# A change to a kernel

A Trainium2 kernel in raw Bass. Each change is traced through the code before it is run; then its result is given, and at the end why.

## The inputs

From the reference program:

~~~python
kernel_name = 'mk_prb_d4_jaxref_r8_0ba322'
~~~

The reference program's inputs, by name, type and shape:

~~~text
L0_attn_hidden_states: float32 [2, 512, 256]
L0_attn_Wq: float32 [256, 256]
L0_attn_bq: float32 [256]
L0_attn_Wk: float32 [256, 256]
L0_attn_bk: float32 [256]
L0_attn_Wv: float32 [256, 256]
L0_attn_bv: float32 [256]
L0_attn_Wo: float32 [256, 256]
L0_attn_bo: float32 [256]
L0_attn_truth_gate: float32 [1]
L0_attn_balance_gate: float32 [1]
L0_attn_order_gate: float32 [1]
L0_attn_justice_gate: float32 [1]
L0_attn_harmony_gate: float32 [1]
L0_ffn_w_gate: float32 [1024, 256]
L0_ffn_w_up: float32 [1024, 256]
L0_ffn_w_down: float32 [256, 1024]
L1_attn_Wq: float32 [256, 256]
L1_attn_Wk: float32 [256, 256]
L1_attn_Wv: float32 [256, 256]
L1_attn_Wo: float32 [256, 256]
L1_attn_Wg1: float32 [256, 16]
L1_attn_Wg2: float32 [16, 256]
L1_attn_norm_weight: float32 [256]
L1_ffn_gate_w: float32 [256, 8]
L1_ffn_w_gate: float32 [8, 256, 176]
L1_ffn_w_up: float32 [8, 256, 176]
L1_ffn_w_down: float32 [8, 176, 256]
L1_ffn_sw_gate: float32 [256, 352]
L1_ffn_sw_up: float32 [256, 352]
L1_ffn_sw_down: float32 [352, 256]
L2_attn_wq: float32 [256, 256]
L2_attn_wk: float32 [256, 64]
L2_attn_wv: float32 [256, 64]
L2_attn_wo: float32 [256, 256]
L2_ffn_router_weight: float32 [8, 256]
L2_ffn_router_bias: float32 [8]
L2_ffn_gate_up_proj: float32 [8, 256, 512]
L2_ffn_gate_up_proj_bias: float32 [8, 512]
L2_ffn_down_proj: float32 [8, 256, 256]
L2_ffn_down_proj_bias: float32 [8, 256]
L3_attn_memory: float32 [256, 128]
L3_attn_Wq: float32 [1024, 256]
L3_attn_Wk: float32 [1024, 128]
L3_attn_Wv: float32 [1024, 128]
L3_attn_Wo: float32 [256, 1024]
L3_attn_log_beta: float32 [8]
L3_attn_g_state: float32 [256]
L3_attn_b_state: float32 [256]
L3_attn_g_mem: float32 [128]
L3_attn_b_mem: float32 [128]
L3_ffn_gate_w: float32 [16, 256]
L3_ffn_expert_gate_up: float32 [16, 352, 256]
L3_ffn_expert_down: float32 [16, 256, 176]
L3_ffn_shared_gate_up: float32 [1408, 256]
L3_ffn_shared_down: float32 [256, 704]
L3_ffn_shared_gate_vec: float32 [1, 256]
~~~

## The kernel

This version passes the check below. Parts that the changes do not touch are left out, as marked.

~~~python
from contextlib import ExitStack
import concourse.bass as bass
from concourse import mybir
F32 = mybir.dt.float32
BF16 = mybir.dt.bfloat16
ALU = mybir.AluOpType
ACT = mybir.ActivationFunctionType
AX = mybir.AxisListType
P = 128
D = 256
KD = D // P
AREA = 17800
WAREA = 6144
B, S = 2, 512
TOK = B * S
NT = TOK // P
TPS = S // P
H, HD = 16, 16
# ... lines 19 to 25 left out
TOPK = (0, 2, 2, 4)
CHUNKS = (8, 14, 16, 28)
LN_EPS = 1e-5
MASKED = -1e30
# ... lines 30 to 35 stand in the diff
    with ExitStack() as ctx:
        def sb(name, shape, dt=F32):
            return ctx.enter_context(nc.sbuf_tensor(name, shape, dt))
        area = sb("area", [P, AREA])
        taken = {0: 0, 1: 0, 3: 0}
        warea = sb("warea", [P, WAREA])
        wtaken = {0: 0, 3: 0}
        def part(layer, shape, area=area, taken=taken, AREA=AREA):
            size = 1
            for k in shape[1:]:
                size *= k
            at = taken[layer]
            taken[layer] = at + size
            assert at + size <= AREA
            names = "abcd"[:len(shape) - 1]
            return area[:, at:at + size].rearrange(f"p ({' '.join(names)}) -> p {' '.join(names)}",
                                                   **dict(zip(names, shape[1:])))
        def wpart(layer, shape):
            return part(layer, shape, warea, wtaken, WAREA)
        def sem(name):
            return ctx.enter_context(nc.semaphore(name))
        bank = [ctx.enter_context(nc.psum_tensor(f"bank{i}", [P, 512], F32)) for i in range(8)]
        ident = sb("ident", [P, P])
# ... lines 59 to 63 left out
        wqkv = [wpart(0, [P, KD, 768]), wpart(0, [P, KD, 768]), sb("wqkv2", [P, KD, 576])]
        wo = [sb(f"wo{n}", [P, KD, D]) for n in range(3)]
# ... lines 66 to 68 left out
        router = [None, sb("router1", [P, KD, 8]), sb("router2", [P, KD, 8]), sb("router3", [P, KD, NE])]
        rbias = sb("rbias", [P, 8])
        dbias = sb("dbias", [8, D])
        gu_bias = sb("gu_bias", [P, CHUNKS[2], 2])
# ... lines 73 to 78 left out
        wg1 = sb("wg1", [P, KD, HD])
# ... lines 80 to 82 left out
        xnT = sb("xnT", [P, KD, TOK])
# ... lines 84 to 90 left out
        qT = part(0, [P, B * NG, S])
        kT = part(0, [P, B * NG, S])
        v = part(0, [P, B * H + 2, TPS, VW])
        taken[1] = taken[0]
        kdT = part(0, [P, B * NG, S])
        raw = part(0, [P, B * H + 2, TPS, VW])
        ao = sb("ao", [P, NT, D])
        aoT = sb("aoT", [P, KD, TOK])
# ... lines 99 to 116 left out
        phase_done = sem("phase_done")
        loaded = [sem(f"weights{n}_loaded") for n in range(4)]
        x_loaded = sem("x_loaded")
        phases = {}
        def barrier(eng):
            n = phases[eng.engine] = phases.get(eng.engine, 0) + 1
            eng.drain().then_inc(phase_done, 1)
            eng.wait_ge(phase_done, 4 * n)
        def mm(o, l, r, start=True, stop=True):
            return nc.tensor.matmul(o, l, r, start=start, stop=stop)
        def total(n):
            pairs = CHUNKS[n] // 2
            t = {"stats_ready": 1, "rstd_ready": 1, "xn_ready": NT, "xn_T": NT, "xnT_ready": NT}
            for k in ("qk_ready", "v_ready", "qk_tok", "qk_T", "qk_copied", "v_copied", "ao_T", "aoT_ready",
                      "o_ready", "o_added"):
# ... lines 132 to 148 left out
        LS = {k: sem(k) for k in total(0)}
        AT = [{k: sum(total(m)[k] for m in range(n)) for k in total(0)} for n in range(4)]
        def vector_norm(dve, n):
# ... lines 152 to 160 left out
            for t in range(NT):
                dve.wait_ge(s["xn_T"], at["xn_T"] + t + 1)
                dve.tensor_copy(xnT[:, :, t * P:(t + 1) * P],
                                bank[t % 2][:, 0:D].rearrange("p (k t) -> p k t", k=KD)).then_inc(s["xnT_ready"], 1)
# ... lines 165 to 174 left out
        def scalar_norm(act, n):
            s, at = LS, AT[n]
            act.wait_ge(s["rstd_ready"], at["rstd_ready"] + 1)
            for t in range(NT):
                if t >= 2:
                    act.wait_ge(s["xn_T"], at["xn_T"] + t - 1)
                act.activation(xn[:, t % 2, :], x[:, t, :], ACT.Identity, bias=nmr[:, t:t + 1],
                               scale=rstd[:, t:t + 1]).then_inc(s["xn_ready"], 1)
        def tensor_norm(pe, n):
            s, at = LS, AT[n]
            for t in range(NT):
# ... lines 186 to 188 left out
                for k in range(KD):
                    last = nc.tensor.transpose(bank[t % 2][:, k * P:(k + 1) * P], xn[:, t % 2, k * P:(k + 1) * P],
                                               ident[:])
# ... lines 192 to 195 left out
        def v_of(t, first=0, count=H):
# ... lines 197 to 308 left out
        silu_tanh = sem("silu_tanh")
# ... lines 310 to 323 left out
        def tensor_out_product(pe, n, t):
            s, at = LS, AT[n]
            pe.wait_ge(s["aoT_ready"], at["aoT_ready"] + t + 1)
            if t >= 2:
                pe.wait_ge(s["o_added"], at["o_added"] + t - 1)
            for k in range(KD):
                last = mm(bank[2 + t % 2][:, 0:D], aoT[:, k, t * P:(t + 1) * P], wo[n][:, k, :], k == 0, k == KD - 1)
            last.then_inc(s["o_ready"], 1)
        def scalar_out(act, n):
            s, at = LS, AT[n]
            for t in range(NT):
                act.wait_ge(s["ao_T"], at["ao_T"] + t + 1)
                act.activation(aoT[:, :, t * P:(t + 1) * P], bank[t % 2][:, 0:D].rearrange("p (k t) -> p k t", k=KD),
                               ACT.Copy).then_inc(s["aoT_ready"], 1)
        def vector_out(dve, n):
# ... lines 339 to 342 left out
            for t in range(NT):
                dve.wait_ge(s["o_ready"], at["o_ready"] + t + 1)
                dve.tensor_tensor(x[:, t, :], x[:, t, :], bank[2 + t % 2][:, 0:D], ALU.add).then_inc(s["o_added"], 1)
# ... lines 346 to 364 left out
        AS = {k: sem(k) for k in ("qm_ready", "score_ready", "diff_ready", "bias_ready", "expP_ready",
# ... lines 366 to 377 left out
        def head_credits(eng, n, names):
            if n == 0:
                for k in names:
                    eng.drain().then_inc(AS[k], CREDIT[k])
        def tensor_heads(pe, n):
            s, at = AS, HEADS_AT[n]
            head_credits(pe, n, ("score_ready", "diff_ready", "turned"))
            def score(bg, i, u):
# ... lines 386 to 397 left out
                if n == 0:
                    pe.wait_ge(s["diff_read"], at["diff_read"] + i * U + u + 1)
                    pe.wait_ge(s["mean_read"], at["mean_read"] + i * U + u + 1)
                    mm(bank[FB + u % 2][:], q, kdT[:, bass.ds(bg, 1), :]).then_inc(s["diff_ready"], 1)
# ... lines 402 to 426 left out
            end = B * H // 2
# ... lines 428 to 440 left out
        def scalar_heads(act, n):
            s, at = AS, HEADS_AT[n]
            head_credits(act, n, ("expP_ready", "diff_read"))
            def body(bg, hp, i):
                for u in range(U):
# ... lines 446 to 456 left out
                    if n == 0:
                        act.wait_ge(s["mean_read"], at["mean_read"] + i * U + u + 3)
                        act.activation(bank[FB + u % 2][:, 0:S - 1], bank[FB + u % 2][:, 0:S - 1], ACT.Abs,
                                       accum_out=sum_diff_all[row]).then_inc(s["diff_read"], 1)
            head_loops(act, body)
        def vector_heads(dve, n):
# ... lines 463 to 515 left out
            end = B * H // 2
# ... lines 517 to 530 left out
        lnz_ready = sem("lnz_ready")
        kn_ready = sem("kn_ready")
        row_ready = sem("row_ready")
        fac_ready = sem("fac_ready")
        gate_exp = sem("gate_exp")
        gates_ready = sem("gates_ready")
        order_ready = sem("order_ready")
# ... lines 538 to 624 left out
        L1 = {k: sem(f"lin_{k}") for k in ("g1_ready", "g1_copied", "qx_ready", "qx_used", "sc_ready", "sc_masked",
                                            "own_ready", "own_read", "st_ready", "st_done", "gate_ready", "gate_th",
                                            "gate_read", "ms_ready", "ms_root")}
        def tensor_linear(pe):
# ... lines 629 to 634 left out
            for t in range(NT):
                first = t % TPS == 0
# ... lines 637 to 639 left out
                mm(bank[7][:, 0:D], g1T[:, ts], wg2[:]).then_inc(s["gate_ready"], 1)
                for g in range(NG):
# ... lines 642 to 647 left out
                    last.then_inc(s["sc_ready"], 1)
# ... lines 649 to 666 left out
        def scalar_linear(act):
            s = L1
            for c in range(2):
                act.wait_ge(s["g1_ready"], c + 1)
                act.activation(g1T[:, c * 512:(c + 1) * 512], bank[c][0:HD, :], ACT.Copy).then_inc(s["g1_copied"], 1)
# ... lines 672 to 676 left out
        def vector_linear(dve):
            s = L1
            for t in range(NT):
                first = t % TPS == 0
                ts = slice(t * P, (t + 1) * P)
                for g in range(NG):
                    if t:
                        dve.wait_ge(s["sc_ready"], (t - 1) * NG + g + 1)
# ... lines 685 to 689 left out
                for g in range(NG):
                    dve.wait_ge(s["sc_ready"], t * NG + g + 1)
# ... lines 692 to 839 left out
        def sync_ffn(sp, n, first, count):
            s, at = LS, AT[n]
            base = sum(CHUNKS[:n])
            with sp.Fori(first, first + count) as p:
                sp.wait_ge(s["guA_used"], at["guA_used"] + p + 1)
                sp.dma_start(wgu[0][:], a["gu"][bass.ds(p * 2 + base, 1), :, :].rearrange("a p n -> (a p) n")).then_inc(s["guA_loaded"], 16)
                if n:
                    sp.dma_start(sel[0][:], a[f"sel{n}"][bass.ds(p * 2, 1), :, :].rearrange("a p n -> (a p) n")).then_inc(s["guA_loaded"], 16)
                sp.wait_ge(s["guB_used"], at["guB_used"] + p + 1)
                sp.dma_start(wgu[1][:], a["gu"][bass.ds(p * 2 + base + 1, 1), :, :].rearrange("a p n -> (a p) n")).then_inc(s["guB_loaded"], 16)
                if n:
                    sp.dma_start(sel[1][:], a[f"sel{n}"][bass.ds(p * 2 + 1, 1), :, :].rearrange("a p n -> (a p) n")).then_inc(s["guB_loaded"], 16)
                sp.wait_ge(s["down_used"], at["down_used"] + p + 1)
                sp.dma_start(wd[:], a["down"][bass.ds(p * 2 + base, 2), :, :].rearrange("a p n -> p a n")).then_inc(s["down_loaded"], 16)
# ... lines 854 to 868 left out
        def tensor_gate_up(pe, n, p, u):
            s, at = LS, AT[n]
            half, c = u // 2, u % 2
            if half == 0:
                inc = 32 if n else 16
                pe.wait_ge(s["guB_loaded" if c else "guA_loaded"], at["guA_loaded"] + p * inc + inc)
            ts = slice(half * 512, half * 512 + 512)
            pe.wait_ge(s["gate_used"], at["gate_used"] + p * 4 + u + lag(n))
            for k in range(KD):
                last = mm(gate_bank(n, u)[:], wgu[c][:, k * P:(k + 1) * P], xnT[:, k, ts], k == 0, k == KD - 1)
            last.then_inc(s["gate_ready"], 1)
            pe.wait_ge(s["up_used"], at["up_used"] + p * 4 + u + lag(n))
            for k in range(KD):
                last = mm(up_bank(n, u)[:], wgu[c][:, (2 + k) * P:(3 + k) * P], xnT[:, k, ts], k == 0, k == KD - 1)
            last.then_inc(s["up_ready"], 1)
            if n:
                pe.wait_ge(s["comb_used"], at["comb_used"] + p * 4 + u + lag(n))
                mm(comb_bank(n, u)[:], sel[c][:], combT[:, ts]).then_inc(s["comb_ready"], 1)
            if half == 1:
                pe.drain().then_inc(s["guB_used" if c else "guA_used"], 1)
        def tensor_down(pe, n, p, half, q):
            s, at = LS, AT[n]
            if half == 0 and q == 0:
                pe.wait_ge(s["down_loaded"], at["down_loaded"] + p * 16 + 16)
            pe.wait_ge(s["h_ready"], at["h_ready"] + p * 4 + 2 * half + 2)
            pe.wait_ge(s["part_added"], at["part_added"] + p * 4 + 2 * half + q + lag(n))
            for r in range(2):
                t = 2 * q + r
                for c in range(2):
                    last = mm(part_bank(n, q)[:, r * D:(r + 1) * D], hT[:, 2 * half + c, t * P:(t + 1) * P], wd[:, c, :],
                              c == 0, c == 1)
            last.then_inc(s["part_ready"], 1)
            if half == 1 and q == 1:
                pe.drain().then_inc(s["down_used"], 1)
        def tensor_ffn(pe, n):
# ... lines 904 to 914 left out
            with pe.Fori(1, CHUNKS[n] // 2) as p:
# ... lines 916 to 918 left out
            down_1(CHUNKS[n] // 2 - 1)
        def scalar_unit(act, n, p, u):
            s, at = LS, AT[n]
            if n == 2:
                act.wait_ge(s["gate_clipped"], at["gate_clipped"] + p * 4 + u + 1)
                act.activation(th[:, u % 2, :], gl[:, u % 2, :], ACT.Tanh, scale=0.5 * 1.702).then_inc(s["tanh_ready"], 1)
            else:
                act.wait_ge(s["gate_ready"], at["gate_ready"] + p * 4 + u + 1)
                act.activation(th[:, u % 2, :], gate_bank(n, u)[:], ACT.Tanh, scale=0.5).then_inc(s["tanh_ready"], 1)
        def scalar_ffn(act, n):
            with act.Fori(0, CHUNKS[n] // 2) as p:
# ... lines 930 to 936 left out
        def vector_clip(dve, p, u):
            s, at = LS, AT[2]
            dve.wait_ge(s["gate_ready"], at["gate_ready"] + p * 4 + u + 1)
            dve.tensor_scalar(gl[:, u % 2, :], gate_bank(2, u)[:], gu_bias[:, bass.ds(p * 2 + u % 2, 1), 0:1], 7.0,
                              ALU.add, ALU.min).then_inc(s["gate_clipped"], 1)
            dve.drain().then_inc(s["gate_used"], 1)
        def vector_unit(dve, n, p, u):
            s, at = LS, AT[n]
            i, h = u % 2, hT[:, u, :]
            if n == 2:
                dve.wait_ge(s["up_ready"], at["up_ready"] + p * 4 + u + 1)
                dve.tensor_scalar(up[:, i, :], up_bank(n, u)[:], gu_bias[:, bass.ds(p * 2 + u % 2, 1), 1:2], 8.0,
                                  ALU.add, ALU.min).then_inc(s["up_used"], 1)
                dve.wait_ge(s["tanh_ready"], at["tanh_ready"] + p * 4 + u + 1)
                dve.scalar_tensor_tensor(gl[:, i, :], th[:, i, :], 1.0, gl[:, i, :], ALU.add, ALU.mult)
                dve.drain()
                dve.scalar_tensor_tensor(gl[:, i, :], up[:, i, :], -6.0, gl[:, i, :], ALU.max, ALU.mult)
                dve.drain()
            else:
                dve.wait_ge(s["tanh_ready"], at["tanh_ready"] + p * 4 + u + 1)
                dve.scalar_tensor_tensor(gl[:, i, :], th[:, i, :], 1.0, gate_bank(n, u)[:], ALU.add, ALU.mult
                                         ).then_inc(s["gate_used"], 1)
                dve.drain()
                dve.wait_ge(s["up_ready"], at["up_ready"] + p * 4 + u + 1)
                if n == 0:
                    dve.scalar_tensor_tensor(h, gl[:, i, :], 0.5, up_bank(n, u)[:], ALU.mult, ALU.mult
                                             ).then_inc(s["up_used"], 1)
                else:
                    dve.tensor_tensor(gl[:, i, :], gl[:, i, :], up_bank(n, u)[:], ALU.mult).then_inc(s["up_used"], 1)
                    dve.drain()
            if n:
                dve.wait_ge(s["comb_ready"], at["comb_ready"] + p * 4 + u + 1)
                dve.tensor_tensor(h, gl[:, i, :], comb_bank(n, u)[:], ALU.mult).then_inc(s["comb_used"], 1)
            dve.drain().then_inc(s["h_ready"], 1)
        def vector_add(dve, n, p, half, q):
            s, at = LS, AT[n]
            dve.wait_ge(s["part_ready"], at["part_ready"] + p * 4 + 2 * half + q + 1)
            t = half * TPS + 2 * q
            dve.tensor_tensor(x[:, t:t + 2, :], x[:, t:t + 2, :],
                              part_bank(n, q)[:].rearrange("p (t n) -> p t n", n=D), ALU.add).then_inc(s["part_added"], 1)
        def vector_ffn(dve, n):
            pairs = CHUNKS[n] // 2
            def unit(p, u, then=None):
                if n == 2 and then:
                    vector_clip(dve, *then)
                vector_unit(dve, n, p, u)
            def rest(p, after):
                unit(p, 1, (p, 2))
                unit(p, 2, (p, 3))
                for q in range(2):
                    vector_add(dve, n, p, 0, q)
                unit(p, 3, after)
            def add_1(p):
                for q in range(2):
                    vector_add(dve, n, p, 1, q)
# ... lines 992 to 997 left out
            with dve.Fori(1, pairs - 1) as p:
# ... lines 999 to 1005 left out
        bias2_ready = sem("bias2_ready")
        bias2_added = sem("bias2_added")
        def tensor_bias2(pe):
            for t in range(NT):
# ... lines 1010 to 1012 left out
                mm(bank[t % 2][:, 0:D], cf[:, (t % 4) * P:(t % 4 + 1) * P], dbias[:]).then_inc(bias2_ready, 1)
# ... lines 1014 to 1018 left out
        wq3 = wpart(3, [P, KD, H3 * HD3])
        wk3 = wpart(3, [P, H3 * HD3])
        wv3 = wpart(3, [P, H3 * HD3])
        wo3 = wpart(3, [P, H3, D])
        mem = sb("mem", [P, 2, P])
        memT = sb("memT", [P, MEM])
        aff = sb("aff", [P, 6])
        lbeta = sb("lbeta", [P, H3])
        st3 = sb("st3", [P, NT + 2, 6])
# ... lines 1028 to 1051 stand in the diff
            act.drain().then_inc(N3["norm1"], 1)
            act.activation(lbeta[:], lbeta[:], ACT.Exp)
            act.drain().then_inc(N3["beta"], 1)
            act.wait_ge(N3["rstd"], 1)
            for t in range(NT):
                act.activation(xn3[:, t, :], xn3[:, t, :], ACT.Identity, bias=nm3[:, t:t + 1], scale=rs3[:, t:t + 1]
                               ).then_inc(N3["normed"], 1)
            for m in range(2):
                act.activation(mem[:, m, :], mem[:, m, :], ACT.Identity, bias=nm3[:, NT + m:NT + m + 1],
                               scale=rs3[:, NT + m:NT + m + 1]).then_inc(N3["normed"], 1)
        def vector_norm3(dve):
            dve.wait_ge(N3["norm1"], 1)
            for t in range(NT):
                dve.bn_stats(st3[:, t, :], xn3[:, t, :])
# ... lines 1066 to 1070 left out
            dve.drain().then_inc(N3["stats"], 1)
            dve.wait_ge(N3["beta"], 1)
            dve.tensor_scalar(lbeta[:], lbeta[:], 0.5, None, ALU.mult)
            dve.drain()
            for t in range(NT):
                dve.wait_ge(N3["turned"], t + 1)
                for k in range(KD):
                    dve.tensor_scalar(aoT[:, k, t * P:(t + 1) * P], bank[t % 2][:, k * P:(k + 1) * P],
                                      aff[:, k:k + 1], aff[:, 2 + k:3 + k], ALU.mult, ALU.add)
                dve.drain().then_inc(N3["copied"], 1)
            dve.wait_ge(N3["turned"], NT + 1)
            dve.tensor_scalar(memT[:], bank[2][:, 0:MEM], aff[:, 4:5], aff[:, 5:6], ALU.mult, ALU.add)
            dve.drain().then_inc(N3["copied"], 1)
            for h in range(H3):
                dve.wait_ge(N3["kv_ready"], h + 1)
                dve.tensor_scalar(K3[:, h, :], bank[4 + h % 2][:, 0:MEM], lbeta[:, h:h + 1], None, ALU.mult
                                  ).then_inc(N3["kv_copied"], 1)
            for c in range(4):
                dve.wait_ge(N3["kv_ready"], H3 + c + 1)
                dve.tensor_copy(V3[:, c // 2, (c % 2) * 512:(c % 2 + 1) * 512], bank[4 + c % 2][:]
                                ).then_inc(N3["kv_copied"], 1)
        def pool_norm3(pool):
            pool.wait_ge(N3["stats"], 1)
# ... lines 1094 to 1100 left out
            pool.drain().then_inc(N3["rstd"], 1)
        def tensor_norm3(pe):
            for t in range(NT):
                pe.wait_ge(N3["normed"], t + 1)
                if t >= 2:
                    pe.wait_ge(N3["copied"], t - 1)
                for k in range(KD):
                    last = nc.tensor.transpose(bank[t % 2][:, k * P:(k + 1) * P], xn3[:, t, k * P:(k + 1) * P], ident[:])
                last.then_inc(N3["turned"], 1)
            pe.wait_ge(N3["normed"], NT + 2)
            for m in range(2):
                last = nc.tensor.transpose(bank[2][:, m * P:(m + 1) * P], mem[:, m, :], ident[:])
            last.then_inc(N3["turned"], 1)
            pe.wait_ge(N3["copied"], NT + 1)
            for h in range(H3):
                if h >= 2:
                    pe.wait_ge(N3["kv_copied"], h - 1)
                mm(bank[4 + h % 2][:, 0:MEM], wk3[:, h * HD3:(h + 1) * HD3], memT[:]).then_inc(N3["kv_ready"], 1)
            for c in range(4):
# ... lines 1120 to 1245 stand in the diff
             (bqkv, "bqkv"), (wo[0], "wo0"), (bo, "bo")],
            [(rope, "rope"), (wqkv[1], "wqkv1"), (wo[1], "wo1"), (router[1], "router1"), (lower, "lower"),
             (decay, "decay"), (decay_q, "decay_q"), (decay_k, "decay_k"), (lam_chunk, "lam_chunk"),
             (own_block, "own_block"), (wg1, "wg1"), (wg2, "wg2"), (norm_w, "norm_w")],
            [(causal, "causal"), (wqkv[2], "wqkv2"), (wo[2], "wo2"), (router[2], "router2"), (rbias, "rbias"),
             (dbias, "dbias"), (gu_bias, "gu_bias")],
            [(wq3, "wq3"), (wk3, "wk3"), (wv3, "wv3"), (wo3, "wo3"), (mem, "mem"), (aff, "aff"), (lbeta, "lbeta"),
             (router[3], "router3")],
        ]
        for n in range(4):
# ... lines 1256 to 1262 stand in the diff
        @block.sync
        def _(sp):
            sp.dma_start(x[:], a["x"]).then_inc(x_loaded, 16)
            for n in range(4):
                if n == 3:
                    sp.wait_ge(phase_done, 4 * 13)
                for dst, name in loads[n]:
                    src = a[name]
                    if load_broadcast(name):
                        src = src.to_broadcast([P] + list(src.shape[1:]))
                    sp.dma_start(dst[:], src).then_inc(loaded[n], 16)
                if n == 2:
                    sync_ffn(sp, 0, 0, CHUNKS[0] // 2)
                    sync_ffn(sp, 1, 0, CHUNKS[1] // 2)
            for n in range(2, 4):
                sync_ffn(sp, n, 0, CHUNKS[n] // 2)
# ... lines 1279 to 1306 stand in the diff
            for n in range(3):
                tensor_norm(pe, n)
                barrier(pe)
# ... lines 1310 to 1336 left out
            pe.wait_ge(loaded[3], LOADS[3])
            tensor_norm3(pe)
            barrier(pe)
# ... lines 1340 to 1350 stand in the diff
            scalar_gates(act)
            for n in range(3):
                scalar_norm(act, n)
# ... lines 1354 to 1377 left out
            barrier(act)
            act.wait_ge(loaded[3], LOADS[3])
            scalar_norm3(act)
# ... lines 1381 to 1390 stand in the diff
            dve.wait_ge(loaded[0], LOADS[0])
            vector_gates(dve)
            for n in range(3):
# ... lines 1394 to 1426 left out
            dve.wait_ge(loaded[3], LOADS[3])
            vector_norm3(dve)
            barrier(dve)
# ... lines 1430 to 1440 stand in the diff
            pool.wait_ge(gates_ready, 1)
            for n in range(3):
                pool_norm(pool, n)
# ... lines 1444 to 1461 left out
                barrier(pool)
            pool_norm(pool, 3)
            barrier(pool)
# ... lines 1465 to 1471 stand in the diff
    c = {"ident": np.eye(P, dtype=np.float32)}
    c["head_mask"] = (p[:, None] // HD == np.arange(GH)[None, :]).astype(np.float32)
    c["causal"] = np.where(p[None, :] > p[:, None], np.float32(MASKED), np.float32(0))
# ... lines 1475 to 1495 left out
    for n, w in ((1, 176), (2, 256), (3, 176)):
        unit = np.arange(CHUNKS[n] * P)
        owner = np.minimum(unit // w, EXPERTS[n])
        sel = np.zeros((CHUNKS[n], CR, P), np.float32)
        for part in range(3):
            sel[unit // P, part * NE + owner, unit % P] = 1
# ... lines 1502 to 1505 left out
def kernel(**inputs):
# ... lines 1507 to 1529 left out
    a["wq3"] = _rows(np, i["L3_attn_Wq"].T)
    a["wk3"], a["wv3"] = i["L3_attn_Wk"].T, i["L3_attn_Wv"].T
    a["wo3"] = _rows(np, i["L3_attn_Wo"].T)
# ... lines 1533 to 1543 left out
    gu, bias = i["L2_ffn_gate_up_proj"], i["L2_ffn_gate_up_proj_bias"]
    ffn.append((wide(gu[:, :, 0::2]), wide(gu[:, :, 1::2]), i["L2_ffn_down_proj"].reshape(-1, D),
                (bias[:, 0::2].reshape(-1), bias[:, 1::2].reshape(-1))))
# ... lines 1547 to 1551 left out
    a["gu"] = np.zeros((sum(CHUNKS), P, GUW), np.float32)
    a["down"] = np.zeros((sum(CHUNKS), P, D), np.float32)
    first = 0
    for n, (g, u, d, b) in enumerate(ffn):
        hidden, width = g.shape[1], CHUNKS[n] * P
        for at, w in ((0, g), (2 * P, u)):
            full = np.zeros((D, width), np.float32)
            full[:, :hidden] = w
            parts = full.reshape(KD, P, CHUNKS[n], P).transpose(2, 1, 0, 3).reshape(CHUNKS[n], P, D)
            a["gu"][first:first + CHUNKS[n], :, at:at + D] = parts
        if b is not None:
            a["gu_bias"] = np.stack([c.reshape(CHUNKS[n], P).T for c in b], 2)
        full = np.zeros((width, D), np.float32)
        full[:hidden] = d
        a["down"][first:first + CHUNKS[n]] = full.reshape(CHUNKS[n], P, D)
        first += CHUNKS[n]
# ... lines 1568 to 1575 left out
~~~

## The check

Each version is built for the chip and then run in the instruction-level simulator with its race detector on. The run must end, and the outputs must be finite and agree with the reference within bounds. A version can fail by a data race, a semaphore race, a deadlock, NaN or inf, wrong values, a read of memory that it has not written, or a refusal by the build. The simulator fills memory that was never written with NaN and refuses most reads of bytes that still belong to an earlier tile.

## Change 1, to the kernel above

~~~diff
--- before.py
+++ after.py
@@ -30,6 +30,7 @@
 H3, HD3 = 8, 128
 MEM = 256
 STEPS3 = 3
+PAIRS_IN = 12
 BARRIERS = 25
 NEWTON = 5
 def build(nc, a, out):
@@ -1028,24 +1029,20 @@
         mv3 = sb("mv3", [P, NT + 2, 2])
         rs3 = sb("rs3", [P, NT + 2])
         nm3 = sb("nm3", [P, NT + 2])
-        xn3 = part(3, [P, NT, D])
         K3 = part(3, [P, H3, MEM])
         V3 = part(3, [P, 2, H3 * HD3])
         xi = [part(3, [P, 512]) for i in range(2)]
-        sc3 = [part(3, [P, TPS, MEM]) for i in range(2)]
-        re3 = part(3, [P, 2, TPS, MEM])
-        w3 = [part(3, [P, TPS, MEM]) for i in range(2)]
+        sc3 = [[part(3, [P, TPS, MEM]) for i in range(2)] for g in range(2)]
+        re3 = [part(3, [P, 2, TPS, MEM]) for g in range(2)]
+        xn3 = re3[1].rearrange("p i t m -> p (i t m)").rearrange("p (t d) -> p t d", d=D)
         wT3 = [part(3, [P, 2, 512]) for i in range(2)]
         mx3 = sb("mx3", [P, 2, TPS])
-        tau = sb("tau", [P, 2, TPS])
-        s1 = sb("s1", [P, 2, TPS])
-        s2 = sb("s2", [P, 2, TPS])
-        na = sb("na", [P, 2, TPS])
-        nb = sb("nb", [P, 2, TPS])
+        tau, s1, s2, na, nb = [[sb(f"{k}{g}", [P, 2, TPS]) for g in range(2)] for k in ("tau", "s1_", "s2_", "na", "nb")]
         N3 = {k: sem(f"mem_{k}") for k in ("stats", "rstd", "normed", "turned", "copied", "kv_ready", "kv_copied",
-                                            "beta", "q_ready", "xi_ready", "xi_used", "sc_ready", "sc_max", "shifted",
-                                            "sums_ready", "tau_ready", "w_rel", "w_ready", "w_T", "wT_ready",
-                                            "o_ready", "o_added", "norm1")}
+                                            "beta", "norm1", "q_ready", "xi_ready", "filled", "taken", "rel_last",
+                                            "w_ready", "w_T", "wT_ready", "wq_ready", "vo_ready")}
+        tau_ready = [sem(f"mem_tau_ready{g}") for g in range(2)]
+        relu_ready = [sem(f"mem_relu_ready{g}") for g in range(2)]
         def scalar_norm3(act):
             for t in range(NT):
                 act.activation(xn3[:, t, :], x[:, t, :], ACT.Identity, bias=nmr[:, t:t + 1], scale=rstd[:, t:t + 1])
@@ -1120,126 +1117,282 @@
                 pe.wait_ge(N3["kv_copied"], H3 + c - 1)
                 mm(bank[4 + c % 2][:], memT[:, (c // 2) * P:(c // 2 + 1) * P], wv3[:, (c % 2) * 512:(c % 2 + 1) * 512]
                    ).then_inc(N3["kv_ready"], 1)
-        wq_s = part(3, [P, KD, HD3])
-        v3_s = part(3, [P, 2, HD3])
-        wo3_s = part(3, [P, D])
-        head3_ready = sem("mem_head_ready")
-        head3_used = sem("mem_head_used")
-        def tensor_attention3(pe, h):
-            n = N3
-            pe.wait_ge(head3_ready, h + 1)
+        USAGE = {"step00": 0, "step10": 1, "step01": 2, "step11": 3, "end0": 4, "start0": 5, "end1": 6, "start1": 7}
+        wq_s = [part(3, [P, KD, HD3]) for g in range(2)]
+        v3_s = [part(3, [P, 2, HD3]) for g in range(2)]
+        wo3_s = [part(3, [P, D]) for g in range(2)]
+        def usage(hp, what, final=False):
+            return 2 + hp * 8 + USAGE[what] - (final and what == "end1")
+        def weights_at(hp, g, st):
+            return hp * 6 + 2 * st + g
+        def tensor_query(pe, g, pair, us):
+            pe.wait_ge(N3["wq_ready"], pair + 1)
             for i in range(2):
-                pe.wait_ge(n["o_added"], h * 8 + 4 * i + 4)
+                pe.wait_ge(N3["taken"], us * 2 + i + 1)
                 for k in range(KD):
-                    last = mm(bank[2 * i][:], wq_s[:, k, :], aoT[:, k, i * 512:(i + 1) * 512], k == 0, k == KD - 1)
-                last.then_inc(n["q_ready"], 1)
+                    last = mm(bank[2 * i][:], wq_s[g][:, k, :], aoT[:, k, i * 512:(i + 1) * 512], k == 0, k == KD - 1)
+                last.then_inc(N3["q_ready"], 1)
+        def tensor_score(pe, g, pair, us):
+            for i in range(2):
+                pe.wait_ge(N3["xi_ready"], us * 2 + i + 1)
+                for t in range(TPS):
+                    last = mm(bank[2 * i + t // 2][:, (t % 2) * MEM:(t % 2 + 1) * MEM], xi[i][:, t * P:(t + 1) * P],
+                              K3[:, bass.ds(pair * 2 + g, 1), :])
+                last.then_inc(N3["filled"], 1)
+        def tensor_state(pe, g, us, wn):
+            for i in range(2):
+                pe.wait_ge(N3["taken"], us * 2 + i + 1)
+                pe.wait_ge(N3["w_ready"], wn * 2 + i + 1)
+                for m in range(2):
+                    for t in range(TPS):
+                        last = nc.tensor.transpose(bank[2 * i + m][:, t * P:(t + 1) * P],
+                                                   re3[g][:, i, t, m * P:(m + 1) * P], ident[:])
+                last.then_inc(N3["w_T"], 1)
+            for i in range(2):
+                pe.wait_ge(N3["wT_ready"], wn * 2 + i + 1)
+                for m in range(2):
+                    last = mm(bank[2 * i][:], v3_s[g][:, m, :], wT3[i][:, m, :], m == 0, m == 1)
+                last.then_inc(N3["q_ready"], 1)
+        def tensor_give(pe, g, us):
+            for i in range(2):
+                pe.wait_ge(N3["xi_ready"], us * 2 + i + 1)
+                for t in range(TPS):
+                    last = mm(bank[2 * i + t // 2][:, (t % 2) * D:(t % 2 + 1) * D], xi[i][:, t * P:(t + 1) * P],
+                              wo3_s[g][:])
+                last.then_inc(N3["filled"], 1)
+        def tensor_turn3(pe, hp, final=False):
             for st in range(STEPS3):
-                for i in range(2):
-                    j = st * 2 + i
-                    pe.wait_ge(n["xi_ready"], h * 8 + j + 1)
-                    for t in range(TPS):
-                        last = mm(bank[2 * i + t // 2][:, (t % 2) * MEM:(t % 2 + 1) * MEM], xi[i][:, t * P:(t + 1) * P],
-                                  K3[:, bass.ds(h, 1), :])
-                    last.then_inc(n["sc_ready"], 1)
-                for i in range(2):
-                    j = st * 2 + i
-                    pe.wait_ge(n["w_ready"], h * 6 + j + 1)
-                    for m in range(2):
-                        for t in range(TPS):
-                            last = nc.tensor.transpose(bank[2 * i + m][:, t * P:(t + 1) * P],
-                                                       w3[i][:, t, m * P:(m + 1) * P], ident[:])
-                    last.then_inc(n["w_T"], 1)
-                    pe.wait_ge(n["wT_ready"], h * 6 + j + 1)
-                    for m in range(2):
-                        last = mm(bank[2 * i][:], v3_s[:, m, :], wT3[i][:, m, :], m == 0, m == 1)
-                    last.then_inc(n["q_ready"], 1)
+                p = hp * STEPS3 + st
+                for g in range(2):
+                    us = usage(hp, f"step{g}{st}" if st < 2 else f"end{g}", final)
+                    if st == 0:
+                        pe.wait_ge(N3["vo_ready"], hp * 2 + g + 1)
+                    tensor_state(pe, g, us, weights_at(hp, g, st))
+                    if st < 2:
+                        tensor_score(pe, g, hp, us)
+                    else:
+                        tensor_give(pe, g, us)
+                        if not final:
+                            tensor_query(pe, g, hp + 1, us + 1)
+                            tensor_score(pe, g, hp + 1, us + 1)
+                    if g == 0:
+                        tensor_gate_up(pe, 3, p, 1)
+                        tensor_gate_up(pe, 3, p, 2)
+                        tensor_down(pe, 3, p, 0, 0)
+                tensor_down(pe, 3, p, 0, 1)
+                tensor_gate_up(pe, 3, p, 3)
+                tensor_down(pe, 3, p, 1, 0)
+                tensor_down(pe, 3, p, 1, 1)
+                tensor_gate_up(pe, 3, p + 1, 0)
+        def tensor_layer3(pe):
+            for g in range(2):
+                tensor_query(pe, g, 0, g)
+                tensor_score(pe, g, 0, g)
+            tensor_gate_up(pe, 3, 0, 0)
+            with pe.Fori(0, H3 // 2 - 1) as hp:
+                tensor_turn3(pe, hp)
+            tensor_turn3(pe, H3 // 2 - 1, final=True)
+            for p in range(PAIRS_IN, CHUNKS[3] // 2):
+                tensor_gate_up(pe, 3, p, 1)
+                tensor_gate_up(pe, 3, p, 2)
+                tensor_down(pe, 3, p, 0, 0)
+                tensor_down(pe, 3, p, 0, 1)
+                tensor_gate_up(pe, 3, p, 3)
+                if p + 1 < CHUNKS[3] // 2:
+                    tensor_gate_up(pe, 3, p + 1, 0)
+                tensor_down(pe, 3, p, 1, 0)
+                tensor_down(pe, 3, p, 1, 1)
+        def scalar_take(act, us):
             for i in range(2):
-                pe.wait_ge(n["xi_ready"], h * 8 + 6 + i + 1)
-                for t in range(TPS):
-                    if t >= 2:
-                        pe.wait_ge(n["o_added"], h * 8 + 4 * i + t + 7)
-                    last = mm(bank[2 * i + t % 2][:, 0:D], xi[i][:, t * P:(t + 1) * P], wo3_s[:])
-                    last.then_inc(n["o_ready"], 1)
-            pe.drain().then_inc(head3_used, 1)
-        def scalar_attention3(act, h):
-            n = N3
-            def take_xi(i, j):
-                act.wait_ge(n["q_ready"], h * 8 + j + 1)
-                act.activation(xi[i][:], bank[2 * i][:], ACT.Copy).then_inc(n["xi_ready"], 1)
-            for i in range(2):
-                take_xi(i, i)
-            for st in range(STEPS3):
-                for it in range(NEWTON + 1):
-                    for i in range(2):
-                        j = st * 2 + i
-                        act.wait_ge(n["tau_ready"], h * 6 * (NEWTON + 1) + st * 2 * (NEWTON + 1) + it * 2 + i + 1)
-                        for t in range(TPS):
-                            if it < NEWTON:
-                                act.activation(re3[:, i, t, :], sc3[i][:, t, :], ACT.Relu, bias=tau[:, i, t:t + 1],
-                                               accum_out=s1[:, i, t:t + 1])
-                            else:
-                                act.activation(re3[:, i, t, :], sc3[i][:, t, :], ACT.Relu, bias=tau[:, i, t:t + 1])
-                        act.drain().then_inc(n["w_rel"], 1)
-                for i in range(2):
-                    j = st * 2 + i
-                    act.wait_ge(n["w_T"], h * 6 + j + 1)
-                    for m in range(2):
-                        act.activation(wT3[i][:, m, :], bank[2 * i + m][:], ACT.Copy)
-                    act.drain().then_inc(n["wT_ready"], 1)
-                    take_xi(i, 2 + j)
-        def vector_attention3(dve, h):
-            n = N3
-            with_tau = h * 6 * (NEWTON + 1)
-            for st in range(STEPS3):
-                for i in range(2):
-                    j = st * 2 + i
-                    dve.wait_ge(n["sc_ready"], h * 6 + j + 1)
-                    for c in range(2):
-                        sc = bank[2 * i + c][:].rearrange("p (t m) -> p t m", m=MEM)
-                        dve.tensor_reduce(mx3[:, i, 2 * c:2 * c + 2], sc, AX.X, ALU.max)
-                    dve.memset(tau[:, i, :], 1.0)
-                    dve.drain()
-                    for c in range(2):
-                        sc = bank[2 * i + c][:].rearrange("p (t m) -> p t m", m=MEM)
-                        dve.tensor_tensor(sc3[i][:, 2 * c:2 * c + 2, :], sc,
-                                          mx3[:, i, 2 * c:2 * c + 2].unsqueeze(2).to_broadcast([P, 2, MEM]), ALU.subtract)
-                    dve.drain().then_inc(n["tau_ready"], 1)
-                for it in range(NEWTON):
-                    for i in range(2):
-                        r = with_tau + st * 2 * (NEWTON + 1) + it * 2 + i + 1
-                        dve.wait_ge(n["w_rel"], r)
-                        for t in range(TPS):
-                            dve.tensor_tensor_reduce(w3[i][:, t, :], re3[:, i, t, :], re3[:, i, t, :], 1.0, 0.0, ALU.mult, ALU.add,
-                                                     s2[:, i, t:t + 1])
-                        dve.drain()
-                        dve.scalar_tensor_tensor(nb[:, i, :], s2[:, i, :], 3.0, s1[:, i, :], ALU.add, ALU.mult)
-                        dve.tensor_tensor(na[:, i, :], s2[:, i, :], s2[:, i, :], ALU.mult)
-                        dve.drain()
-                        dve.reciprocal(nb[:, i, :], nb[:, i, :])
-                        dve.drain()
-                        dve.scalar_tensor_tensor(na[:, i, :], na[:, i, :], -1.0, nb[:, i, :], ALU.add, ALU.mult)
-                        dve.drain()
-                        dve.tensor_tensor(tau[:, i, :], tau[:, i, :], na[:, i, :], ALU.subtract)
-                        dve.drain()
-                        dve.tensor_scalar(tau[:, i, :], tau[:, i, :], MEM ** -0.5, 1.0, ALU.max, ALU.min)
-                        dve.drain().then_inc(n["tau_ready"], 1)
-                for i in range(2):
-                    r = with_tau + st * 2 * (NEWTON + 1) + NEWTON * 2 + i + 1
-                    dve.wait_ge(n["w_rel"], r)
-                    dve.tensor_tensor(w3[i][:], re3[:, i, :, :], re3[:, i, :, :], ALU.mult)
-                    dve.drain().then_inc(n["w_ready"], 1)
+                act.wait_ge(N3["q_ready"], us * 2 + i + 1)
+                act.activation(xi[i][:], bank[2 * i][:], ACT.Copy).then_inc(N3["xi_ready"], 1)
+        def scalar_newton(act, g, step, it):
+            act.wait_ge(tau_ready[g], step * (NEWTON + 1) + it + 1)
             for i in range(2):
                 for t in range(TPS):
-                    dve.wait_ge(n["o_ready"], h * 8 + 4 * i + t + 1)
-                    dve.tensor_tensor(x[:, i * TPS + t, :], x[:, i * TPS + t, :], bank[2 * i + t % 2][:, 0:D], ALU.add)
-                    dve.drain().then_inc(n["o_added"], 1)
-        def pool_attention3(pool):
-            with pool.Fori(0, H3) as h:
-                pool.wait_ge(head3_used, h + 1)
-                pool.tensor_copy(wq_s[:], wq3[:, :, bass.ds(h * HD3, HD3)])
-                pool.tensor_copy(v3_s[:], V3[:, :, bass.ds(h * HD3, HD3)])
-                pool.tensor_copy(wo3_s[:], wo3[:, bass.ds(h, 1), :])
-                pool.drain().then_inc(head3_ready, 1)
+                    last = act.activation(re3[g][:, i, t, :], sc3[g][i][:, t, :], ACT.Relu, bias=tau[g][:, i, t:t + 1],
+                                          accum_out=s1[g][:, i, t:t + 1])
+                last.then_inc(relu_ready[g], 1)
+        def scalar_last(act, g, step, wn):
+            act.wait_ge(tau_ready[g], step * (NEWTON + 1) + NEWTON + 1)
+            for i in range(2):
+                for t in range(TPS):
+                    last = act.activation(re3[g][:, i, t, :], sc3[g][i][:, t, :], ACT.Relu, bias=tau[g][:, i, t:t + 1])
+                last.then_inc(N3["rel_last"], 1)
+        def scalar_copy_weights(act, wn):
+            for i in range(2):
+                act.wait_ge(N3["w_T"], wn * 2 + i + 1)
+                act.activation(wT3[i][:, 0, :], bank[2 * i][:], ACT.Copy)
+                act.activation(wT3[i][:, 1, :], bank[2 * i + 1][:], ACT.Copy).then_inc(N3["wT_ready"], 1)
+        def scalar_turn3(act, hp, final=False):
+            for st in range(STEPS3):
+                p = step = hp * STEPS3 + st
+                more = st < 2 or not final
+                us = [usage(hp, f"step{g}{st}" if st < 2 else f"end{g}", final) for g in range(2)]
+                scalar_last(act, 0, step, weights_at(hp, 0, st))
+                scalar_unit(act, 3, p, 0)
+                scalar_newton(act, 1, step, 2)
+                scalar_copy_weights(act, weights_at(hp, 0, st))
+                scalar_take(act, us[0])
+                scalar_newton(act, 1, step, 3)
+                if st == 2 and more:
+                    scalar_take(act, us[0] + 1)
+                scalar_newton(act, 1, step, 4)
+                scalar_unit(act, 3, p, 1)
+                if more:
+                    scalar_newton(act, 0, step + 1, 0)
+                scalar_last(act, 1, step, weights_at(hp, 1, st))
+                if more:
+                    scalar_newton(act, 0, step + 1, 1)
+                scalar_unit(act, 3, p, 2)
+                scalar_copy_weights(act, weights_at(hp, 1, st))
+                scalar_take(act, us[1])
+                if more:
+                    scalar_newton(act, 0, step + 1, 2)
+                    if st == 2:
+                        scalar_take(act, us[1] + 1)
+                    scalar_newton(act, 0, step + 1, 3)
+                scalar_unit(act, 3, p, 3)
+                if more:
+                    scalar_newton(act, 1, step + 1, 0)
+                    scalar_newton(act, 0, step + 1, 4)
+                    scalar_newton(act, 1, step + 1, 1)
+        def scalar_layer3(act):
+            scalar_take(act, 0)
+            scalar_newton(act, 0, 0, 0)
+            scalar_take(act, 1)
+            for g, it in ((0, 1), (0, 2), (0, 3), (1, 0), (0, 4), (1, 1)):
+                scalar_newton(act, g, 0, it)
+            with act.Fori(0, H3 // 2 - 1) as hp:
+                scalar_turn3(act, hp)
+            scalar_turn3(act, H3 // 2 - 1, final=True)
+            with act.Fori(PAIRS_IN, CHUNKS[3] // 2) as p:
+                for u in range(4):
+                    scalar_unit(act, 3, p, u)
+        def vector_scores(dve, g, us):
+            for i in range(2):
+                dve.wait_ge(N3["filled"], us * 2 + i + 1)
+                sc = [bank[2 * i + c][:].rearrange("p (t m) -> p t m", m=MEM) for c in range(2)]
+                for c in range(2):
+                    dve.tensor_reduce(mx3[:, i, 2 * c:2 * c + 2], sc[c], AX.X, ALU.max)
+                dve.drain()
+                for c in range(2):
+                    last = dve.tensor_tensor(sc3[g][i][:, 2 * c:2 * c + 2, :], sc[c],
+                                             mx3[:, i, 2 * c:2 * c + 2].unsqueeze(2).to_broadcast([P, 2, MEM]),
+                                             ALU.subtract)
+                last.then_inc(N3["taken"], 1)
+            dve.memset(tau[g][:], 1.0).then_inc(tau_ready[g], 1)
+        def vector_newton(dve, g, step, it):
+            for i in range(2):
+                dve.wait_ge(relu_ready[g], step * 2 * NEWTON + it * 2 + i + 1)
+                for t in range(TPS):
+                    dve.tensor_tensor_reduce(re3[g][:, i, t, :], re3[g][:, i, t, :], re3[g][:, i, t, :], 1.0, 0.0,
+                                             ALU.mult, ALU.add, s2[g][:, i, t:t + 1])
+            dve.drain()
+            dve.scalar_tensor_tensor(nb[g][:], s2[g][:], 3.0, s1[g][:], ALU.add, ALU.mult)
+            dve.tensor_tensor(na[g][:], s2[g][:], s2[g][:], ALU.mult)
+            dve.drain()
+            dve.reciprocal(nb[g][:], nb[g][:])
+            dve.drain()
+            dve.scalar_tensor_tensor(na[g][:], na[g][:], -1.0, nb[g][:], ALU.add, ALU.mult)
+            dve.drain()
+            dve.tensor_tensor(tau[g][:], tau[g][:], na[g][:], ALU.subtract).then_inc(tau_ready[g], 1)
+        def vector_output3(dve, us):
+            dve.drain()
+            for i in range(2):
+                dve.wait_ge(N3["filled"], us * 2 + i + 1)
+                for c in range(2):
+                    t = i * TPS + 2 * c
+                    last = dve.tensor_tensor(x[:, t:t + 2, :], x[:, t:t + 2, :],
+                                             bank[2 * i + c][:].rearrange("p (t n) -> p t n", n=D), ALU.add)
+                last.then_inc(N3["taken"], 1)
+            dve.drain()
+        def vector_turn3(dve, hp, final=False):
+            for st in range(STEPS3):
+                p = step = hp * STEPS3 + st
+                more = st < 2 or not final
+                def after(g):
+                    us = usage(hp, f"step{g}{st}" if st < 2 else f"end{g}", final)
+                    if st == 2:
+                        vector_output3(dve, us)
+                    return us + (st == 2)
+                vector_newton(dve, 1, step, 2)
+                vector_unit(dve, 3, p, 0)
+                vector_newton(dve, 1, step, 3)
+                us = after(0)
+                if more:
+                    vector_scores(dve, 0, us)
+                vector_newton(dve, 1, step, 4)
+                vector_unit(dve, 3, p, 1)
+                if more:
+                    vector_newton(dve, 0, step + 1, 0)
+                    vector_newton(dve, 0, step + 1, 1)
+                vector_unit(dve, 3, p, 2)
+                vector_add(dve, 3, p, 0, 0)
+                us = after(1)
+                if more:
+                    vector_newton(dve, 0, step + 1, 2)
+                    vector_scores(dve, 1, us)
+                vector_add(dve, 3, p, 0, 1)
+                if more:
+                    vector_newton(dve, 0, step + 1, 3)
+                vector_unit(dve, 3, p, 3)
+                if more:
+                    vector_newton(dve, 1, step + 1, 0)
+                    vector_newton(dve, 0, step + 1, 4)
+                vector_add(dve, 3, p, 1, 0)
+                if more:
+                    vector_newton(dve, 1, step + 1, 1)
+                vector_add(dve, 3, p, 1, 1)
+        def vector_layer3(dve):
+            dve.drain().then_inc(N3["taken"], 2)
+            vector_scores(dve, 0, 0)
+            vector_newton(dve, 0, 0, 0)
+            vector_scores(dve, 1, 1)
+            for g, it in ((0, 1), (0, 2), (0, 3), (1, 0), (0, 4), (1, 1)):
+                vector_newton(dve, g, 0, it)
+            with dve.Fori(0, H3 // 2 - 1) as hp:
+                vector_turn3(dve, hp)
+            vector_turn3(dve, H3 // 2 - 1, final=True)
+            for p in range(PAIRS_IN, CHUNKS[3] // 2):
+                for u in range(3):
+                    vector_unit(dve, 3, p, u)
+                vector_add(dve, 3, p, 0, 0)
+                vector_add(dve, 3, p, 0, 1)
+                vector_unit(dve, 3, p, 3)
+                vector_add(dve, 3, p, 1, 0)
+                vector_add(dve, 3, p, 1, 1)
+        def pool_square(pool, g, wn):
+            for i in range(2):
+                pool.wait_ge(N3["rel_last"], wn * 2 + i + 1)
+                pool.tensor_tensor(re3[g][:, i, :, :], re3[g][:, i, :, :], re3[g][:, i, :, :], ALU.mult
+                                   ).then_inc(N3["w_ready"], 1)
+        def pool_query_weights(pool, pair):
+            for g in range(2):
+                pool.tensor_copy(wq_s[g][:], wq3[:, :, bass.ds((pair * 2 + g) * HD3, HD3)])
+            pool.drain().then_inc(N3["wq_ready"], 1)
+        def pool_value_weights(pool, pair, g):
+            pool.tensor_copy(v3_s[g][:], V3[:, :, bass.ds((pair * 2 + g) * HD3, HD3)])
+            pool.tensor_copy(wo3_s[g][:], wo3[:, bass.ds(pair * 2 + g, 1), :].rearrange("p a d -> p (a d)"))
+            pool.drain().then_inc(N3["vo_ready"], 1)
+        def pool_turn3(pool, hp, final=False):
+            for st in range(STEPS3):
+                for g in range(2):
+                    pool_square(pool, g, weights_at(hp, g, st))
+                    if st == 0 and g == 1 and not final:
+                        pool.wait_ge(N3["filled"], usage(hp, "step00") * 2)
+                        pool_query_weights(pool, hp + 1)
+            if not final:
+                for g in range(2):
+                    pool.wait_ge(N3["filled"], usage(hp, f"end{g}") * 2 + 2)
+                    pool_value_weights(pool, hp + 1, g)
+        def pool_layer3(pool):
+            pool_query_weights(pool, 0)
+            for g in range(2):
+                pool_value_weights(pool, 0, g)
+            with pool.Fori(0, H3 // 2 - 1) as hp:
+                pool_turn3(pool, hp)
+            pool_turn3(pool, H3 // 2 - 1, final=True)
         LOADS = [0, 0, 0, 0]
         loads = [
             [(ident, "ident"), (head_mask, "head_mask"), (gates, "gates"), (order_pos, "order_pos"), (wqkv[0], "wqkv0"),
@@ -1256,7 +1409,6 @@
             LOADS[n] = 16 * len(loads[n])
         LN_S = 6.238324625039508
         out_stored = sem("out_stored")
-        PAIRS_IN = 8
         def load_broadcast(name):
             return a[name].shape[0] == 1
         block = ctx.enter_context(nc.Block())
@@ -1279,28 +1431,6 @@
             sp.wait_ge(phase_done, 4 * BARRIERS)
             sp.dma_start(out, x[:]).then_inc(out_stored, 16)
             sp.wait_ge(out_stored, 16)
-        def tensor_ffn_pair(pe, n, p):
-            for u in range(3):
-                tensor_gate_up(pe, n, p, u)
-            tensor_down(pe, n, p, 0, 0)
-            tensor_down(pe, n, p, 0, 1)
-            tensor_gate_up(pe, n, p, 3)
-            tensor_down(pe, n, p, 1, 0)
-            tensor_down(pe, n, p, 1, 1)
-        def scalar_ffn_pair(act, n, p):
-            for u in range(4):
-                scalar_unit(act, n, p, u)
-        def vector_ffn_pair(dve, n, p):
-            for u in range(3):
-                vector_unit(dve, n, p, u)
-            vector_add(dve, n, p, 0, 0)
-            vector_add(dve, n, p, 0, 1)
-            vector_unit(dve, n, p, 3)
-            vector_add(dve, n, p, 1, 0)
-            vector_add(dve, n, p, 1, 1)
-        def ffn_loop(eng, pair, n, first=0, count=None):
-            with eng.Fori(first, first + (count or CHUNKS[n] // 2 - first)) as p:
-                pair(eng, n, p)
         @block.tensor
         def _(pe):
             pe.wait_ge(loaded[0], LOADS[0])
@@ -1340,11 +1470,7 @@
             tensor_route(pe, 3)
             barrier(pe)
             tensor_ffn_start(pe, 3)
-            pe.drain().then_inc(head3_used, 1)
-            with pe.Fori(0, H3) as h:
-                tensor_attention3(pe, h)
-                tensor_ffn_pair(pe, 3, h)
-            ffn_loop(pe, tensor_ffn_pair, 3, PAIRS_IN)
+            tensor_layer3(pe)
             barrier(pe)
         @block.scalar
         def _(act):
@@ -1381,10 +1507,7 @@
             barrier(act)
             scalar_route(act, 3)
             barrier(act)
-            with act.Fori(0, H3) as h:
-                scalar_attention3(act, h)
-                scalar_ffn_pair(act, 3, h)
-            ffn_loop(act, scalar_ffn_pair, 3, PAIRS_IN)
+            scalar_layer3(act)
             barrier(act)
         @block.vector
         def _(dve):
@@ -1430,11 +1553,7 @@
             vector_route(dve, 3)
             barrier(dve)
             vector_ffn_start(dve, 3)
-            dve.drain().then_inc(N3["o_added"], 8)
-            with dve.Fori(0, H3) as h:
-                vector_attention3(dve, h)
-                vector_ffn_pair(dve, 3, h)
-            ffn_loop(dve, vector_ffn_pair, 3, PAIRS_IN)
+            vector_layer3(dve)
             barrier(dve)
         @block.gpsimd
         def _(pool):
@@ -1465,7 +1584,7 @@
             pool_norm3(pool)
             barrier(pool)
             barrier(pool)
-            pool_attention3(pool)
+            pool_layer3(pool)
             barrier(pool)
 def _constants(np):
     p = np.arange(P)
~~~

### Trace

1. The diff, hunk by hunk.
- Constants: `PAIRS_IN` moves to the top and goes from 8 to 12.
- Buffers: `xn3` becomes a view of `re3[1]`. `w3` goes. `sc3`, `re3`, `tau`, `s1`, `s2`, `na`, `nb` get a copy per head parity g. N3 gets new names, plus `tau_ready[g]` and `relu_ready[g]`.
- Attention: the functions are rewritten so that two heads alternate in banks 0 to 3 and three FFN pairs run per head pair. `wq_s`, `v3_s`, `wo3_s` are doubled. Pool now squares the weights. The Newton clamp goes.
- The `ffn_loop` helpers go, and the four engine blocks call `*_layer3`.

2. Space in `area`, in floats per partition: K3 2048, V3 2048, xi 1024, sc3 4·1024 = 4096, re3 2·2048 = 4096, wT3 2048, wq_s 512, v3_s 512, wo3_s 512. The sum is 16896, or 67584 bytes, against 17800, or 71200 bytes. It fits with 3616 bytes over. The small `sb` tensors add 5·32 = 160 bytes. `xn3` needs 8·256 = 2048 floats, exactly `re3[1]`.

3. Does the `xn3` alias collide? `xn3` is written in `scalar_norm3` and last read by `tensor_norm3`'s transposes. Each engine then meets a `barrier` before its layer-3 function. `re3[1]` is first written by `scalar_newton(act, 1, 0, 0)`, after that barrier. Closed.

4. Bank usage counts. `vector_layer3` gives `taken` 2. Query us=0 waits for 1 and 2; `vector_scores(dve, 0, 0)` raises it to 4, which query us=1 needs (3, 4); scores us=1 raises it to 6, and `tensor_state` at step00 (us=2) waits for 5 and 6. For hp=0 the usages are 2,3,4,5, end0 6, start0 7, end1 8, start1 9; hp=1 begins at 10. In the final turn end1 is 8−1 in the offset, directly after end0. Each usage adds two to `q_ready`, `xi_ready`, `filled` and `taken`. The counts agree.

5. Can PE overwrite a bank still read? In `tensor_state` the transposes fill 2i and 2i+1 after `taken`; ACT copies both and raises `wT_ready`; PE then writes bank 2i. `xi_ready` covers ACT's read of 2i before the scores or give write both banks, and bank 2i+1 was released by `wT_ready` or `taken`. The other i uses other banks. No conflict among banks 0 to 3. The FFN bank helpers stand in left-out lines.

6. Newton counts. Per step `tau_ready[g]` gets 1 from the memset and 5 from Newton: `step*(NEWTON+1)+it+1` gives 1 for step 0, it 0; 6 for `scalar_last`; 7 for step 1. `relu_ready[g]` gets 10 per step; the vector waits for `step*10+it*2+i+1`. Step 11, it 4, i 1 gives 120, the total. `sc3` is finished before the memset's increment, since VectorE's queue is in order and the increment comes from a later instruction.

7. Reuse of `re3[g]`. Relu writes it, VectorE squares it in place, drains, and then raises `tau_ready`. `scalar_last` raises `rel_last`, Pool squares in place and raises `w_ready`, PE transposes, then fills scores. ACT's next write waits for `tau_ready` of the next step, raised after `filled`. That chain also protects `sc3[g]` and `tau[g]` from early rewriting. The Trainium skill says consecutive Pool instructions are no barrier between its cores; here each Pool instruction on `re3[g]` reads only ACT's bytes after a semaphore, on its own partitions, so that hazard does not arise.

8. Same-engine hazards on VectorE: the skill warns that a back-to-back read-after-write is stale without a wait. `s2` is drained before `nb`; `nb`, reciprocal and `na` are drained apart. `tau` is next read after a `relu_ready` wait that depends on its own increment, with further drains. `mx3` is drained before the subtract. `vector_output3` drains before and after touching `x`, which `vector_add` also updates. Closed.

9. Pool's copies. `pool_query_weights(hp+1)` waits for `filled >= usage(step00)*2`, 4 at hp=0: us 0 and 1 are both filled, so both queries have read `wq_s`. `v3_s[g]` and `wo3_s[g]` wait for end_g·2+2, after the last give. `vo_ready` starts at 2 and PE waits for hp*2+g+1; `wq_ready` starts at 1 and `pair+1` is waited for. Closed.

10. Is there a cycle among the engines? At st=2, ACT does `newton(1,3)` and then takes start0. That needs PE's query, which needs `taken` from `vector_output3`, after vector `newton(1,3)`, already fed by ACT. Then scores 0, ACT `newton(1,4)`, `unit1`. PE's `gate_up` 1 and 2 follow; `down(0,0)` needs units 0 and 1, which VectorE reaches before anything needing PE's g=1 state. ACT's `last(1)` comes before `copy_weights` for g=1. VectorE `n(0,2)` follows ACT's take of end1, whose xi lets PE give; start1's query is released by `after(1)`, earlier than `scores(1)`. `add(0,1)` comes after the g=1 state on both sides. `add(1,0)` waits for nothing held behind `down(1,1)`. No cycle.

11. FFN coverage: 4 turns × 3 steps give pairs 0 to 11. Each ends with `gate_up(p+1, 0)`, so pair 12 starts at u=1 in the tail, and `p + 1 < 14` guards the last. ACT's tail loops 12 and 13. `hT` half 0 of pair p has been read before `gate_up(p+1,0)`, so `unit0` does not overwrite live data.

12. Does dropping the clamp give inf or a wrong root? At tau=1 the largest entry contributes 1, so s2≥1. Every relu is at most tau, so s2 ≤ tau·s1, and where s2≥1 the decrement is at most tau·(s2²−1)/((s2+3)s2), below tau; where s2<1 it is negative: tau stays positive and s1>0. The worst flat row, 256 equal scores: tau goes 1, 0.0116, 0.123, 0.058, 0.0625, the root 1/16, after four of five steps. With 255 scores at −0.5: 0.5185, 0.5685, 0.5524, where s2≈1.005. It converges.

13. Legality: Pool touches only SBUF; `tensor_tensor` and `scalar_tensor_tensor` operands start at partition 0. `usage` subtracts a Python False from a loop expression; whether the expression accepts it is not on the page.

14. Nothing found fails. The riskiest access is the in-place sharing of `re3[g]` by ACT, VectorE, Pool and PE, closed by `relu_ready`, `tau_ready`, `rel_last`, `w_ready`, `filled` and the next step's `tau_ready` in turn. Residual risk sits in the left-out lag and bank helpers and in single increments replacing drains. The forecast is a pass.

Verdict before the run: it passes the check (chance of passing: 76 in 100).

### Result

The version passed the check.

## Why change 1 passed

A near version deadlocked:

~~~text
DeadlockException: Deadlock detected!
simulate(): machine quiescent with 16 timeline(s) still parked — deadlock:
  core 0 I-3396: parked on SemWait { wait: SyncWait { sync_type: semaphore, id: 191, ant_name: Some("mem_taken"), wait_mode: sem_ge_imm, wait_value: Some(65), wait_reg: None }, receive_overhead_ns: 12 }
  core 0 I-5262: parked on SemWait { wait: SyncWait { sync_type: semaphore, id: 194, ant_name: Some("mem_w_T"), wait_mode: sem_ge_imm, wait_value: Some(47), wait_reg: None }, receive_overhead_ns: 8 }
[cut]
~~~

From that version to this one:

~~~diff
--- before.py
+++ after.py
@@ -1122,6 +1122,6 @@
         v3_s = [part(3, [P, 2, HD3]) for g in range(2)]
         wo3_s = [part(3, [P, D]) for g in range(2)]
-        def usage(hp, what):
-            return 2 + hp * 8 + USAGE[what]
+        def usage(hp, what, final=False):
+            return 2 + hp * 8 + USAGE[what] - (final and what == "end1")
         def weights_at(hp, g, st):
             return hp * 6 + 2 * st + g
@@ -1165,5 +1165,5 @@
                 p = hp * STEPS3 + st
                 for g in range(2):
-                    us = usage(hp, f"step{g}{st}" if st < 2 else f"end{g}")
+                    us = usage(hp, f"step{g}{st}" if st < 2 else f"end{g}", final)
                     if st == 0:
                         pe.wait_ge(N3["vo_ready"], hp * 2 + g + 1)
@@ -1229,5 +1229,5 @@
                 p = step = hp * STEPS3 + st
                 more = st < 2 or not final
-                us = [usage(hp, f"step{g}{st}" if st < 2 else f"end{g}") for g in range(2)]
+                us = [usage(hp, f"step{g}{st}" if st < 2 else f"end{g}", final) for g in range(2)]
                 scalar_last(act, 0, step, weights_at(hp, 0, st))
                 scalar_unit(act, 3, p, 0)
@@ -1313,5 +1313,5 @@
                 more = st < 2 or not final
                 def after(g):
-                    us = usage(hp, f"step{g}{st}" if st < 2 else f"end{g}")
+                    us = usage(hp, f"step{g}{st}" if st < 2 else f"end{g}", final)
                     if st == 2:
                         vector_output3(dve, us)
~~~

The near version broke at the bank usage count in the last turn. With `final=True` the queries and scores of "start0" are skipped under `if not final:`, so end1 must take the number directly after end0. The printed `usage(...)` subtracts `(final and what == "end1")`.

For hp=3, end0 is 2+24+4 = 30, and its `vector_output3` brings `mem_taken` to 64. End1 becomes 32−1 = 31: `tensor_state` waits for 63 and 64, which are reached. ACT and VectorE pass the same `final`, so `q_ready`, `xi_ready` and `filled` agree.

The near version kept 32 and waited for 32·2+1 = 65, which is the message's `wait_value: Some(65)` on `mem_taken`. The only increments still to come were those after end1's own give, behind that wait. The second printed wait, `mem_w_T` at 47, is `weights_at(3, 1, 2)` = 23, 23·2+1: ACT's `scalar_copy_weights` waiting for the transposes PE never reached. The message names semaphores, not engines, and is cut, but both values match these lines.

The deciding rule comes from the code: a `wait_ge` is met only if enough increments come from instructions that are not themselves held behind it. The simulator passed this version; a chip run is not run.

The trace in hindsight. The forecast was right. Step 4 decided it: in the final turn end1 drops by one, "directly after end0". Its "8−1 in the offset" is loose: 8 is end1's usage number at hp=0, and the offset in `USAGE` is 6, so 6−1. The last turn's real values are 30 and 31.

Step 12 has small slips. "0.123" should be 0.122 (0.01160 + 0.11086 = 0.12246). "0.5685" should be 0.5681 (0.5185 + 0.0496). "s2≈1.005" is what the rounded 0.5524 gives; the unrounded 0.55243 gives about 1.006. The convergence stands, though "worst flat row" was asserted rather than shown.

Step 10 walked the st=2 order with start0 present, not the final turn.

The pass settles step 13's doubt about subtracting False from a loop expression, and in the simulator step 14's about the unseen lag and bank helpers, on which steps 5 and 14 leaned.

To carry over. When a peeled last iteration skips work that bumps a shared running count, recompute the later wait values of that iteration by hand on every engine using the count.
